# A change to a kernel

A Trainium2 kernel in raw Bass for eight cores. Each change is traced through the code before it is run; then its result is given, and at the end why.

## The inputs

From the reference program:

~~~python
kernel_name = 'mk_macaron_d1_jaxref_2048_f2dcb5'
~~~

The reference program's inputs, by name, type and shape, before any split over the cores:

~~~text
L0_attn_x: float32 [16, 2048, 2048]
L0_attn_q_kernel: float32 [2048, 2048]
L0_attn_k_kernel: float32 [2048, 512]
L0_attn_v_kernel: float32 [2048, 512]
L0_attn_out_kernel: float32 [2048, 2048]
L0_ffn_in_gamma: float32 [2048]
L0_ffn_in_beta: float32 [2048]
L0_ffn_agg_w: float32 [2048, 2048]
L0_ffn_agg_b: float32 [2048]
L0_ffn_pn_gamma: float32 [2048]
L0_ffn_pn_beta: float32 [2048]
L0_ffn_d1_w: float32 [2048, 8192]
L0_ffn_d1_b: float32 [8192]
L0_ffn_d2_w: float32 [8192, 2048]
L0_ffn_d2_b: float32 [2048]
L0_ffn_bc_w: float32 [2048, 2048]
L0_ffn_bc_b: float32 [2048]
L0_ffn_gate_w: float32 [2048, 2048]
L0_ffn_gate_b: float32 [2048]
L0_ffn_out_gamma: float32 [2048]
L0_ffn_out_beta: float32 [2048]
~~~

## The kernel

This version passes the check below. Parts that the changes do not touch are left out, as marked.

~~~python
import math
from contextlib import ExitStack
import numpy as np
import concourse.bass as bass
import concourse.mybir as mybir
from concourse.bass_utils import run_bass_kernel_spmd
F32 = mybir.dt.float32
BF16 = mybir.dt.bfloat16
AF = mybir.ActivationFunctionType
ALU = mybir.AluOpType
AX = mybir.AxisListType.X
TWO_PI = 2.0 * math.pi
TWO_PI_A = 6.28125
TWO_PI_B = float(np.float32(TWO_PI - TWO_PI_A))
TWO_PI_C = float(np.float32(TWO_PI - TWO_PI_A - TWO_PI_B))
PI_LO = float(np.nextafter(np.float32(math.pi), np.float32(0)))
ROUND = 12582912.0
INV_FREQ = (np.float32(1.0) / np.power(np.float32(10000.0), np.arange(0, 128, 2, dtype=np.float32)
                                       / np.float32(128))).astype(np.float32)
S, T, D, HF, HD, NH, NKV, KSTEPS = 2, 2048, 2048, 8192, 128, 16, 4, 4
G = NH // NKV
KT = D // 128
TT = T // 128
NT = S * TT
KVW = NKV * HD
EXP_SHIFT = 16.0
NB = NT // 4
NU = NB * NH
NJ = NU * 8
# ... lines 30 to 36 stand in the diff
RING = (6, 4)
GATE_FROM = 12
GATE_LAST = 112
KEPT = range(18, 32)
PART = len(KEPT) // 2
def block(L):
    if L < 8:
        return "agg", 0, L
    if L >= NBLK - 8:
        return "bc", 0, L - (NBLK - 8)
    ks, i = divmod(L - 8, 64)
    return ("d1", ks, i) if i < 32 else ("d2", ks, i - 32)
def cast_block(f, L):
    return f == 0 and L >= NBLK - 8
def kept(f, L):
    stage, ks, i = block(L)
    return KEPT.index(i) if f == 0 and stage == "d2" and ks and i in KEPT else None
def chain_steps():
    idle = [("idle",)] * 2
    def norm(key, turn):
        yield ("stats", key)
        yield from idle
        yield ("mean", key)
        yield ("dev", key)
        yield ("norm", key)
        if turn is not None:
            yield from idle
            yield ("turn", turn)
            yield ("copy", turn)
            yield from idle
    yield from norm("x", None)
    yield from norm("in", 0)
    for L in range(NBLK):
        stage, ks, i = block(L)
        if stage == "d1" and i == 0:
# ... lines 72 to 107 left out
    out, before = {}, {}
# ... lines 109 to 144 left out
def thought_uses():
    for f in range(2):
        turned = "TA"[f]
        for step in STEPS[f]:
            if step[0] == "lout":
                yield ("acc", f, "last"), "A", "v"
            elif step[0] == "mean":
                yield ("ls", f, step[1]), "A", "v"
            elif step[0] == "turn":
                yield ("tr", f, step[1]), turned, "v"
            elif step[0] == "turnh":
                yield ("h", f, step[1], step[2]), turned, "v"
            elif step[0] == "block":
# ... lines 158 to 160 left out
                elif stage != "d1" and i == 0:
# ... lines 162 to 165 left out
    filled, emptied, before, last, n = {}, {}, {}, {}, {"v": 0, "a": 0}
# ... lines 167 to 170 left out
        before[key] = last.get(bank)
# ... lines 172 to 174 left out
def gate_chunks():
    out, q, total = [], 0, NT * 4
    for L in range(NBLK):
        if L < GATE_FROM:
            upto = 0
        elif L < FIRST:
# ... lines 181 to 206 left out
def acc_done(J):
    u, j = divmod(J, 8)
    return u * 8 + max(j, 1)
def build_nc():
# ... lines 211 to 218 left out
    for name, shape in [
        ("qk", [D, NH * HD]), ("kk", [D, KVW]), ("vk", [D, KVW]), ("ok", [NH * HD, D]),
# ... lines 221 to 233 left out
    vd = dint("vd", [S, NKV, 128, TT, HD], BF16)
    sgd = dint("sgd", [S, T, D], BF16)
    gwv, qkv_, kkv, vkv, okv = (w[k].rearrange("(a p) n -> p a n", p=128)
                                for k in ("gw", "qk", "kk", "vk", "ok"))
    def rows_of(t, n):
        return t[n // TT, (n % TT) * 128:(n % TT) * 128 + 128, :]
# ... lines 240 to 249 left out
    with ExitStack() as st:
# ... lines 251 to 294 left out
        wbig = sb("wbig", [128, KT, D], BF16)
# ... lines 296 to 332 left out
        with ExitStack() as sc:
# ... lines 334 to 336 left out
            cosT = sb2("cosT", [128, TT, 64])
            sinT = sb2("sinT", [128, TT, 64])
            wkv = sb2("wkv", [128, KT, 2 * KVW], BF16)
# ... lines 340 to 346 left out
            vq = sb2("vq", [128, NKV, 4, HD], BF16)
# ... lines 348 to 352 left out
            with ExitStack() as sc2:
                def sb2t(n, s, d=F32):
                    return sc2.enter_context(nc.sbuf_tensor(n, s, d))
                ang, rnd, red, pos = (sb2t(n, [128, TT, 64])[:, :, :] for n in ("ang", "rnd", "red", "pos"))
            qk = sb2("qkb", [128, 2, D + KVW], BF16)
# ... lines 358 to 360 left out
        with ExitStack() as sc:
# ... lines 362 to 365 left out
            with ExitStack() as sc2:
                kr = sc2.enter_context(nc.sbuf_tensor("kr", [128, 2, T], BF16))
                vr = sc2.enter_context(nc.sbuf_tensor("vr", [128, 2, TT, HD], BF16))
# ... lines 369 to 399 left out
        d_wb = sem("d_wb")
# ... lines 401 to 403 left out
        d_gw = [sem(f"d_gw{i}") for i in range(4)]
# ... lines 405 to 437 left out
        d_wkv = sem("d_wkv")
# ... lines 439 to 443 left out
        d_vs = sem("d_vs")
# ... lines 445 to 456 left out
        a_pj = sem("a_pj")
# ... lines 458 to 513 left out
        def home(f, L):
# ... lines 515 to 518 left out
            if i < 8:
                return wbig[:, 2 * i:2 * i + 2, :]
# ... lines 521 to 535 left out
        def to_block(chain):
            while True:
                step = next(chain)
                if step[0] == "block":
                    stage, ks, i = block(step[1])
                    if stage == "d1" and i % 8 == 7:
                        next(chain)
                    return
        def tile_at(n):
            s, qb = BLOCKS[n // 4]
            return s * TT + qb * 4 + TILES[n % 4]
# ... lines 547 to 556 left out
        def prog_sync():
# ... lines 558 to 568 left out
            def thought(f):
# ... lines 570 to 597 left out
                def load_last_kv(g):
                    s, kv = divmod(g, NKV)
# ... lines 600 to 602 left out
                    e.dma_start(t["win"][:, g % 3, 1, :], vd[s, kv].rearrange("p i d -> p (i d)")).then_inc(
# ... lines 604 to 607 left out
                else:
                    for s in range(S):
                        e.dma_start(t["win"][:, 3, s, :], qd[s * TT + TT - 1].rearrange(
# ... lines 611 to 613 left out
                for step in STEPS[f]:
# ... lines 615 to 617 left out
                    elif step[0] == "lred":
# ... lines 619 to 621 left out
                    elif step == ("copy", 0):
                        e.wait_ge(v_tn, f * 6 + 1)
                        load_norm(f, ("png", "pnb"))
                    elif step[0] == "block":
                        if f == 0 and step[1] + 4 < FIRST:
                            load_units(step[1] + 4)
                        if f == 0 and 8 <= step[1] + 2 < FIRST:
                            store(step[1] + 2)
                        for L in LOADS_AT[f][step[1]]:
                            load(L)
                    yield step
            def store_sig(n):
                e.wait_ge(v_sg, n + 1)
                e.dma_start(rows_of(sgd, n), sg[:, n % 2, :]).then_inc(d_sg[n % 2], 16)
            def ffn1():
                e.wait_ge(g_zero, 2)
                load_last(0, x_in)
                load_norm(0, ("ing", "inb"))
                chain = thought(0)
                for L in range(NBLK):
                    to_block(chain)
                    for q in GATE[L]:
                        n, c = divmod(q, 4)
                        if c == 1 and n:
                            store_sig(n - 1)
                        if q == NT * 4 - 1:
                            store_sig(NT - 1)
                for i in range(2):
                    e.wait_ge(d_sg[i], 16 * (NT // 2))
            def proj():
                def load(n):
                    sl = n % 3
                    if n >= 3:
                        e.wait_ge(a_l1, n - 2)
                        e.wait_ge(d_x1[sl], 16 * (n // 3))
                    e.dma_start(x2t[:, sl, :], rows_of(x_in, n)).then_inc(d_xa[sl], 16)
                    if n >= 2:
                        e.wait_ge(v_x1, n - 1)
                    e.dma_start(sg2[:, n % 2, :], rows_of(sgd, n)).then_inc(d_sl[n % 2], 16)
# ... lines 661 to 666 stand in the diff
                    e.dma_start(qd[m], qT[:, :, :]).then_inc(d_qs, 16)
                    if m % 4 == 3:
# ... lines 669 to 683 stand in the diff
                        store_x1(n + 2)
                    if n:
                        store_qkv(n - 1)
                e.wait_ge(d_qs, 16 * NT)
                e.wait_ge(d_ks, 16 * (NT // 4))
                e.wait_ge(d_vs, 16 * (NT // 4))
                for i in range(3):
                    e.wait_ge(d_x1[i], 16 * len(range(i, NT, 3)))
            def attend():
                def load_group(g):
                    b, kv = divmod(g, NKV)
                    s, qb = BLOCKS[b]
                    n0 = s * TT + qb * 4
                    sl = g % 2
                    if g >= 2:
                        e.wait_ge(p_s, (g - 1) * 64)
                    e.dma_start(kr[:, sl, :], kd[s, kv]).then_inc(d_k[sl], 16)
                    e.dma_start(qr[:, sl, :, :, :].rearrange("d n h t -> d n (h t)"),
                                qd[n0:n0 + 4, :, kv * 4:kv * 4 + 4, :].rearrange(
                                    "n d h t -> d n (h t)")).then_inc(d_q[sl], 16)
                    if g >= 2:
                        e.wait_ge(p_pv, (g - 1) * 32)
                    e.dma_start(vr[:, sl, :, :], vd[s, kv]).then_inc(d_v[sl], 16)
                def load_x(n):
                    if n >= 2:
                        e.wait_ge(d_xo[n % 2], 16 * (n // 2))
                    e.dma_start(xa[:, n % 2, :], rows_of(xs1, tile_at(n))).then_inc(d_xr[n % 2], 16)
                def store_x(n):
                    e.wait_ge(v_op, 4 * n + 4)
                    e.dma_start(rows_of(xs2, tile_at(n)), xa[:, n % 2, :]).then_inc(d_xo[n % 2], 16)
                def load_piece(q):
                    c, t = divmod(q, 4)
                    if q == 8:
                        e.wait_ge(p_s, 2 * NJ)
                        e.wait_ge(p_pv, NJ)
                    elif q < 8 and q % 4 == 0:
# ... lines 720 to 732 stand in the diff
                        load_group(g + 1)
                    if i == 4 and g >= 5:
                        store_x(g - 5)
                        if g - 3 < NT - 4:
                            load_x(g - 3)
                    if J >= CHAIN_FROM:
                        next(chain, None)
                store_x(NT - 5)
                for _ in chain:
                    pass
                arrive(e)
                for q in range(16):
                    load_piece(q)
            def last_out_and_ffn2():
                def store_piece(q):
                    c, t = divmod(q, 4)
                    e.wait_ge(v_op, 4 * (NT - 4) + q + 1)
                    e.dma_start(rows_of(xs2, tile_at(NT - 4 + t))[:, c * 512:(c + 1) * 512], piece(q)).then_inc(
                        d_to, 16)
                def load(n):
                    sl = n % 6
                    if n == 3:
                        e.wait_ge(d_to, 256)
                    if n >= 6:
                        e.wait_ge(d_y[sl], 16 * (n // 6))
                    e.dma_start(x4[sl], rows_of(xs2, n)).then_inc(d_x4[sl], 16)
                def store(n):
                    e.wait_ge(v_y, n + 1)
                    e.dma_start(rows_of(y_out, n), x4[n % 6]).then_inc(d_y[n % 6], 16)
                for n in range(3):
                    load(n)
                for q in range(16):
                    store_piece(q)
                for n in range(NT + 3):
# ... lines 767 to 779 left out
        def prog_pool():
# ... lines 781 to 791 left out
            for i, c in enumerate((HD / D, 1.0 / KVW, HD * 1e-6, 1e-6)):
# ... lines 793 to 811 left out
            def thought(f):
                t = spaces[f]
                def load(L):
                    if not cast_block(f, L):
                        return
                    slot, ld, val = win_sem(f, L)
                    wait_slot(e, f, L)
                    e.dma_start(home(f, L), block_fp32(L)).then_inc(ld, 16)
                i = 0
                for step in STEPS[f]:
                    if step[0] == "dev":
                        i += 1
                        e.wait_ge(v_ve, f * 6 + i)
                        e.tensor_tensor(t["tq"][:, 2:3], t["tq"][:, 1:2], pw[:, 0:1],
                                        ALU.pow).then_inc(g_tr, 1)
                    elif step[0] == "block":
                        for L in LOADS_AT[f][step[1]]:
                            load(L)
                    yield step
            def load_out(g, b):
                e.dma_start(g[:, :], w["outg"][None, :].broadcast_to([128, D])).then_inc(d_out, 16)
                e.dma_start(b[:, :], w["outb"][None, :].broadcast_to([128, D])).then_inc(d_out, 16)
            def gate_ln(n):
                e.wait_ge(v_st, n + 1)
                if n:
                    e.wait_ge(g_ln, n)
                rsqrt(mv[:, n % 2, 1:2], mv[:, n % 2, 0:1], sA[:, n, 0:1], sA[:, n, 1:2], 1e-5, g_ln)
            def ffn1():
                zero_consts(0)
                chain = thought(0)
                e.dma_start(gbrow[:, :], w["gb"][None, :]).then_inc(d_gb, 16)
                load_out(gOB1, bOB1)
                for L in range(NBLK):
                    to_block(chain)
                    if L == 0:
                        for c in range(4):
                            e.dma_start(wbig[:, :, c * 512:(c + 1) * 512],
                                        gwv[:, :, c * 512:(c + 1) * 512]).then_inc(d_gw[c], 16)
                    if L == GATE_FROM:
                        gate_ln(0)
                        gate_ln(1)
                    for q in GATE[L]:
                        n, c = divmod(q, 4)
# ... lines 855 to 861 stand in the diff
                for j in range(64):
                    e.memset(freq[:, j:j + 1], float(INV_FREQ[j])).then_inc(g_tab, 1)
                e.iota(pos, pattern=[[128, TT], [0, 64]], base=0, channel_multiplier=1,
                       allow_small_or_imprecise_dtypes=True).then_inc(g_tab, 1)
                def copy_outer(i):
                    m, q = divmod(i, 4)
                    rows = slice(q * 512, (q + 1) * 512)
                    e.dma_start(outer[m, rows, :], w["bcw" if m else "aggw"][rows, :]).then_inc(d_outer, 16)
                def ln_out(n):
                    sl = n % 2
                    e.wait_ge(v_u2, n + 1)
                    if n:
                        e.wait_ge(g_l1, n)
                    if n >= 2:
                        e.wait_ge(a_v, n - 1)
                    rsqrt(mv2[:, sl, 1:2], mv2[:, sl, 0:1], lnr2[:, sl, 0:1], lnr2[:, sl, 1:2], 1e-6, g_l2)
                def ln_att(n):
                    sl = n % 2
                    e.wait_ge(v_s1, n + 1)
                    e.wait_ge(g_l2, n + 1)
                    if n >= 2:
                        e.wait_ge(a_l1, n - 1)
                    rsqrt(mv[:, sl, 1:2], mv[:, sl, 0:1], lnr[:, sl, 0:1], lnr[:, sl, 1:2], 1e-5, g_l1)
                ln_out(0)
                ln_att(0)
                ln_out(1)
                ln_att(1)
                ln_out(2)
                for n in range(NT):
                    sl = n % 2
                    if n + 2 < NT:
                        ln_att(n + 2)
                    if n + 3 < NT:
                        ln_out(n + 3)
# ... lines 896 to 906 left out
            def ffn2_last():
# ... lines 908 to 918 left out
                for c in range(4):
# ... lines 920 to 923 left out
                    e.dma_start(wbig[:, :, c * 512:(c + 1) * 512],
# ... lines 925 to 935 left out
            e.dma_start(wbig[:, :, :], okv[:, :, :]).then_inc(d_wb, 16)
            chain = thought(1)
            for J in range(CHAIN_FROM, NJ):
                next(chain, None)
            for _ in chain:
# ... lines 941 to 945 left out
        def prog_act():
# ... lines 947 to 950 left out
            def thought(f):
                t = spaces[f]
                if f == 0:
                    cast(0)
                    cast(1)
                for step in STEPS[f]:
                    if f == 0 and step[0] == "block" and step[1] + 2 < FIRST:
                        cast(step[1] + 2)
                    if step[0] == "lscore":
                        g = step[1]
                        e.wait_ge(p_lscore, g + 1)
                        e.activation(t["hb"][:, g * 64:g * 64 + 64], banks[f][0][:, (g % 2) * 64:(g % 2) * 64 + 64],
                                     AF.Exp, bias=-EXP_SHIFT, scale=1.0).then_inc(a_lexp, 1)
                    elif step[0] == "gelu":
                        _, ks, cb = step
                        e.wait_ge(p_u, PU["d1", f, ks, cb])
                        if (ks, cb) != (0, 0):
                            e.wait_ge(p_u, PU["h", f, ks - (cb == 0), (cb - 1) % 4])
                        e.activation(t["hb"][:, :], banks[f][0][:, :], AF.Gelu).then_inc(a_u, 1)
                    yield step
# ... lines 971 to 981 left out
                if n + 2 < NT:
                    load_x(n + 2)
            def ffn1():
                load_x(0)
                load_x(1)
                chain = thought(0)
                for L in range(NBLK):
                    to_block(chain)
                    if L == GATE_FROM:
                        normalise(0)
                    for q in GATE[L]:
                        n, c = divmod(q, 4)
                        if c == 0 and n + 1 < NT:
                            normalise(n + 1)
                        e.wait_ge(p_g, q + 1)
                        if c == 0 and n >= 2:
                            e.wait_ge(d_sg[n % 2], 16 * (n // 2))
                        e.activation(sg[:, n % 2, c * 512:(c + 1) * 512], pg[q % 4][:, :], AF.Tanh,
                                     scale=0.5).then_inc(a_th, 1)
            def proj():
                def out_norm(n):
                    sl = n % 2
                    e.wait_ge(g_l2, n + 1)
                    e.activation(sg2[:, sl, :], uu[:, :], AF.Identity, bias=lnr2[:, sl, 1:2],
                                 scale=lnr2[:, sl, 0:1]).then_inc(a_v, 1)
                def att_norm(n):
                    sl = n % 2
                    e.wait_ge(g_l1, n + 1)
                    if n:
                        e.wait_ge(p_trq, TRQ["x1", n - 1])
                    if n >= 2:
                        e.wait_ge(a_ss, 2 * n - 2)
                    e.activation(xn2[:, :], x2t[:, n % 3, :], AF.Identity, bias=lnr[:, sl, 1:2],
                                 scale=lnr[:, sl, 0:1]).then_inc(a_l1, 1)
# ... lines 1016 to 1022 stand in the diff
                    b = pt[(TRQ[key] - 1) % 4]
                    e.activation(dst, b[:, 0:width * 128].rearrange("p (a b) -> p a b", b=128),
                                 AF.Identity).then_inc(a_tr, 1)
                def empty_qk(m):
                    if m:
                        e.wait_ge(d_qs, 16 * m)
                    for h in range(2):
                        empty(("q%d" % h, m), qT[:, h * 8:h * 8 + 8, :], 8)
                    if m >= 4 and m % 4 == 0:
                        e.wait_ge(d_ks, 16 * (m // 4))
                    empty(("k", m), kq[:, :, (m % 4) * 128:(m % 4) * 128 + 128], 4)
                out_norm(0)
                att_norm(0)
                out_norm(1)
                out_norm(2)
                e.wait_ge(v_sin, 1)
                e.activation(sinT[:, :, :], red, AF.Sin).then_inc(a_tab, 1)
                e.wait_ge(v_cos, 1)
                e.activation(cosT[:, :, :], ang, AF.Sin).then_inc(a_tab, 1)
                e.wait_ge(a_tab, 2)
                for n in range(NT + 1):
                    sl = n % 2
                    if n < NT:
                        if n >= 2:
                            e.wait_ge(p_trq, TRQ["k", n - 2])
                        take(n, 0)
                        if n + 1 < NT:
                            att_norm(n + 1)
                        take(n, 1)
                        take(n, 2)
                        take(n, 3)
                        take(n, 4)
                        e.wait_ge(a_pj, n * 6 + 5)
                        if n >= 2:
                            e.wait_ge(g_rms, n - 1)
                        if n:
                            e.wait_ge(a_ss, 2 * n)
                        e.wait_ge(p_trq, TRQ["x1", min(n + 1, NT - 1)])
                        e.activation(xn2[:, :], qk[:, sl, 0:D], AF.Square,
                                     accum_out=ssq[:, sl, 0:1]).then_inc(a_ss, 1)
# ... lines 1063 to 1070 stand in the diff
                        c = n * 6 + 5
                        e.wait_ge(p_pj, c + 1)
                        if n >= 4 and n % 4 == 0:
# ... lines 1074 to 1079 stand in the diff
                    if u:
                        e.wait_ge(a_rc, u)
                        e.wait_ge(v_enc, u)
                    e.activation(rc[:, :], pM[u % 2][:, :], AF.Ln).then_inc(a_ls, 1)
                    e.wait_ge(a_ls, u + 1)
                    e.activation(rc[:, :], rc[:, :], AF.Exp, scale=-1.0).then_inc(a_rc, 1)
                chain = thought(1)
                for J in range(NJ):
                    for i in range(2):
                        kt = 2 * J + i
                        e.wait_ge(p_s, kt + 1)
                        if J >= 4 and i == 0:
                            e.wait_ge(p_pv, J - 3)
                            e.wait_ge(v_acc, acc_done(J - 4))
                        e.activation(pP[:, J % 4, i * 512:(i + 1) * 512], pS[kt % 3][:, :], AF.Exp,
                                     bias=-EXP_SHIFT, scale=1.0).then_inc(a_ex, 1)
                    if J % 8 == 5 and J >= 8:
                        invert(J // 8 - 1)
                    if J >= CHAIN_FROM:
                        next(chain, None)
                invert(NU - 1)
                for _ in chain:
                    pass
            def ffn2_last():
                def normalise(n):
                    e.wait_ge(g_ln4, n + 1)
                    if n >= 2:
                        e.wait_ge(p_x4, 2 * (n - 1))
                    e.activation(xn4[:, n % 2, :], x4[n % 6], AF.Identity, bias=sA[:, n, 1:2],
                                 scale=sA[:, n, 0:1]).then_inc(a_ln4, 1)
                def out_norm(n):
                    e.wait_ge(g_l4, n + 1)
                    e.activation(sg4[n % 4], u4[:, n % 2, :], AF.Identity, bias=lnr2[:, n % 2, 1:2],
                                 scale=lnr2[:, n % 2, 0:1]).then_inc(a_v4, 1)
                normalise(0)
# ... lines 1115 to 1138 left out
        def prog_dve():
# ... lines 1140 to 1161 left out
            def spread(f, dst):
                for i in range(8):
                    s, j = divmod(i, 4)
# ... lines 1165 to 1174 left out
            def thought(f):
# ... lines 1176 to 1194 left out
                for step in STEPS[f]:
# ... lines 1196 to 1198 left out
                    if kind == "lred":
                        seq(e.memset(t["tfm"][:, :, :, :], 0.0))
                        e.wait_ge(a_lexp, 2 * NKV)
                        e.tensor_reduce(ta[:, 0:32].rearrange("p (g h) -> p g h", h=4),
                                        t["hb"][:, :].rearrange("p (g i h) -> p g h i", i=TT, h=4), AX,
# ... lines 1204 to 1206 left out
                    elif kind == "lquot":
# ... lines 1208 to 1213 left out
                    elif kind == "ladd":
                        e.wait_ge(d_con, 160 * f + 96)
                        add_up(("acc", f, "last"))
                    elif kind == "stats":
                        if key == "x":
                            e.wait_ge(d_con, 160 * f + 96)
                        elif key != "in":
# ... lines 1221 to 1225 left out
                    elif kind == "dev":
# ... lines 1227 to 1232 left out
                    elif kind == "norm":
# ... lines 1234 to 1242 left out
                    elif kind == "copy":
# ... lines 1244 to 1246 left out
                    elif kind == "copyh":
# ... lines 1248 to 1251 left out
                    elif kind == "last":
                        add_up(("acc", f, KSTEPS - 1))
                        e.tensor_copy(t["tnb"][:, :], th).then_inc(v_tn, 1)
                    elif kind == "out":
# ... lines 1256 to 1263 left out
            def ffn1():
                build_sel(0)
                build_bsel(bsel1)
                chain = thought(0)
# ... lines 1268 to 1283 left out
                for L in range(NBLK):
                    to_block(chain)
# ... lines 1286 to 1289 left out
                    for q in GATE[L]:
                        n, c = divmod(q, 4)
# ... lines 1292 to 1301 left out
                for _ in chain:
# ... lines 1303 to 1305 left out
            def tables():
                e.wait_ge(g_tab, 65)
                fb = freq[:, :].unsqueeze(1).broadcast_to([128, TT, 64])
# ... lines 1309 to 1321 left out
            def proj():
                def mix(n):
                    sl = n % 2
                    e.wait_ge(d_sl[sl], 16 * (n // 2 + 1))
                    seq(e.tensor_tensor(sg2[:, sl, :], sg2[:, sl, :], bcB1[:, n // TT, :], ALU.mult))
# ... lines 1327 to 1352 left out
                def rope(n, i):
                    sl, it = n % 2, n % TT
                    src = qk[:, sl, 0:D] if i == 0 else qk[:, sl, D:D + KVW]
# ... lines 1356 to 1360 left out
                    e.tensor_scalar(cosR[:, i, 0:64], cosT[:, it, :], r, None, ALU.mult)
                    e.tensor_scalar(cosR[:, i, 64:128], cosT[:, it, :], r, None, ALU.mult)
                    e.tensor_scalar(sinR[:, i, 0:64], sinT[:, it, :], r, -1.0, ALU.mult, ALU.mult)
                    seq(e.tensor_scalar(sinR[:, i, 64:128], sinT[:, it, :], r, None, ALU.mult))
# ... lines 1365 to 1395 left out
            def project_out(i):
                n, c = divmod(i, 4)
# ... lines 1398 to 1408 left out
            def attend():
                build_sel(1)
                chain = thought(1)
                def add_pair(J):
                    u, j = divmod(J, 8)
# ... lines 1414 to 1429 left out
                def normalise(u):
                    b, h = divmod(u, NH)
# ... lines 1432 to 1437 left out
                for u in range(NU + 1):
                    for j in range(8):
# ... lines 1440 to 1445 left out
                        if u < NU and u * 8 + j >= CHAIN_FROM:
                            next(chain, None)
                for _ in chain:
                    pass
            def ffn2_last():
# ... lines 1451 to 1462 left out
                def mix(n):
# ... lines 1464 to 1466 left out
                    seq(e.tensor_tensor(sg4[sl], sg4[sl], bcB4[:, n // TT, :], ALU.mult))
# ... lines 1468 to 1479 left out
                for i in range(16):
# ... lines 1481 to 1484 left out
                    elif 2 <= i < 10:
                        next(rows)
                    elif i == 10:
                        next(rows, None)
                        in_stats(0)
                    elif i == 11:
                        in_stats(1)
                    elif i == 12:
                        halve_out(1, gOB4, bOB4)
                    elif i == 14:
# ... lines 1495 to 1512 left out
        def prog_pe():
            e = nc.tensor
            def thought(f):
                t = spaces[f]
                acc_bank, turn_bank = banks[f]
                ls = tn = 0
                def turn(key, src):
                    wait_emptied(e, BEFORE[key])
                    for i in range(4):
                        q = e.transpose(turn_bank[:, i * 128:(i + 1) * 128], src[:, i * 128:(i + 1) * 128],
                                        ident[:, :])
                    q.then_inc(p_u, 1)
                e.wait_ge(v_sel, f + 1)
                for step in STEPS[f]:
                    kind, key = step[0], step[1] if len(step) > 1 else None
                    if kind == "lscore":
                        s, kv = divmod(key, NKV)
                        if key == 0:
                            e.wait_ge(d_lq, 32)
                        else:
                            e.wait_ge(a_lexp, key)
                        e.wait_ge(d_lkv[key % 3], 32 * (key // 3 + 1))
                        ql = t["win"][:, 3, s, :].rearrange("d (h t) -> d h t", t=128)
                        for i in range(TT):
                            c = (key % 2) * 64 + i * 4
                            q = e.matmul(acc_bank[:, c:c + 4], t["win"][:, key % 3, 0, i * 128:(i + 1) * 128],
                                         ql[:, kv * 4:kv * 4 + 4, 127], start=True, stop=True)
                        q.then_inc(p_lscore, 1)
                    elif kind == "lvalue":
                        e.wait_ge(a_lexp, key + 1)
                        for i in range(TT):
                            c = key * 64 + i * 4
                            q = e.matmul(acc_bank[:, 128 + key * 4:132 + key * 4],
                                         t["win"][:, key % 3, 1, i * 128:(i + 1) * 128], t["hb"][:, c:c + 4],
                                         start=(i == 0), stop=(i == TT - 1))
                        q.then_inc(p_lval, 1)
                    elif kind == "lsum":
                        e.wait_ge(v_last, 2)
                        e.matmul(acc_bank[:, 192:224], ones1[:, :], t["tnb"][:, 0:32], start=True,
# ... lines 1552 to 1558 stand in the diff
                                q = e.matmul(acc_bank[32 * j:32 * j + 32, :], enc[:, h, :],
                                             wbig[:, h, j * 512:(j + 1) * 512], start=(h == 0),
                                             stop=(h == NH - 1), tile_position=(0, 32 * j))
                        q.then_inc(p_u, 1)
                    elif kind == "mean":
                        ls += 1
                        e.wait_ge(v_ls, f * 6 + ls)
                        wait_emptied(e, BEFORE["ls", f, key])
                        e.matmul(acc_bank[:, 0:2], t["avg"][:, :], t["tmv"][:, :], start=True,
                                 stop=True).then_inc(p_u, 1)
                    elif kind == "turn":
                        tn += 1
                        e.wait_ge(v_tn, f * 6 + tn)
                        turn(("tr", f, key), t["tnb"])
                    elif kind == "turnh":
                        _, ks, cb = step
                        e.wait_ge(a_u, EMPTIED["d1", f, ks, cb][1])
                        turn(("h", f, ks, cb), t["hb"])
                    elif kind == "block":
                        L = step[1]
                        stage, ks, i = block(L)
                        per = {"d1": 8, "d2": 32, "agg": 8, "bc": 8}[stage]
                        use = (("d1", f, ks, i // 8) if stage == "d1" else
                               ("acc", f, ks if stage == "d2" else stage))
                        if i % per == 0:
                            wait_emptied(e, BEFORE[use])
                            if stage == "d2":
                                e.wait_ge(v_u, EMPTIED["h", f, ks, 3][1])
                            elif stage != "d1" or i == 0:
                                e.wait_ge(v_u, EMPTIED["tr", f, {"agg": 0, "d1": ks + 1, "bc": 5}[stage]][1])
                        if (f, L) in WIN:
                            slot, ld, val = win_sem(f, L)
                            e.wait_ge(ld, val)
                        elif ks == 1 and kept(f, L) is not None and kept(f, L) % PART == 0:
                            e.wait_ge(d_kept[kept(f, L) // PART], 16 * PART)
                        rows = home(f, L)
                        for a in range(2):
                            if f == 0 and L < FIRST:
                                e.wait_ge((v_cast, a_cast)[a], L + 1)
                            kt = (i % per) * 2 + a
                            if stage == "d2":
                                lhs = t["t2fm"][:, kt // 16, kt % 4, (kt // 4) % 4, :]
                            else:
                                lhs = t["tfm"][:, kt % 4, kt // 4, :]
                            for j in range(4):
                                q = e.matmul(acc_bank[32 * j:32 * j + 32, :], lhs,
                                             rows[:, a, j * 512:(j + 1) * 512],
                                             start=(kt == 0), stop=False, tile_position=(0, 32 * j))
# ... lines 1607 to 1617 left out
            def spread(f, bsel):
                e.wait_ge(v_bsel, f + 1)
                e.wait_ge(v_u, EMPTIED["acc", f, "bc"][1])
                for i in range(8):
                    s, j = divmod(i, 4)
# ... lines 1623 to 1626 left out
            def gate(pg, xfm, gbrow, n, c, p_done, a_emptied):
# ... lines 1628 to 1630 left out
                for kt in range(KT):
                    e.matmul(pg[q % 4][:, :], xfm[:, n % 2, kt, :], wbig[:, kt, c * 512:(c + 1) * 512],
                             start=(kt == 0), stop=False)
                e.matmul(pg[q % 4][:, :], ones1[0:1, :], gbrow[0:1, c * 512:(c + 1) * 512], start=False,
                         stop=True).then_inc(p_done, 1)
            def ffn1():
                chain = thought(0)
# ... lines 1638 to 1647 left out
                for L in range(NBLK):
                    to_block(chain)
                    if L == GATE_FROM:
                        turn_x(0)
                        e.wait_ge(d_gb, 16)
                    for q in GATE[L]:
                        n, c = divmod(q, 4)
                        if n == 0:
                            e.wait_ge(d_gw[c], 16)
                        if c == 0:
                            e.wait_ge(v_x, 2 * n + 2)
                        gate(pg, xfm, gbrow, n, c, p_g, a_th)
                        if c == 1 and n + 1 < NT:
                            turn_x(n + 1)
                for _ in chain:
                    pass
                for _ in spread(0, bsel1):
                    pass
            def proj():
                def turn(key, src, width):
                    i = TRQ[key] - 1
                    if i >= 4:
                        by, val = TURNED[TURNS[i - 4]]
                        e.wait_ge(v_tr if by == "v" else a_tr, val)
                    for j in range(width):
                        q = e.transpose(pt[i % 4][:, j * 128:(j + 1) * 128], src[:, j * 128:(j + 1) * 128],
                                        ident[:, :])
                    q.then_inc(p_trq, 1)
                def turn_x(n):
                    e.wait_ge(a_l1, n + 1)
                    for h in range(2):
                        turn(("x%d" % h, n), xn2[:, h * 1024:(h + 1) * 1024], 8)
                def turn_qk(n):
                    e.wait_ge(v_rope, n + 1)
                    for h in range(2):
                        turn(("q%d" % h, n), qk[:, n % 2, h * 1024:(h + 1) * 1024], 8)
                    turn(("k", n), qk[:, n % 2, D:D + KVW], 4)
                def chunk(n, i):
# ... lines 1686 to 1704 stand in the diff
                        chunk(n, i)
                    if n + 1 < NT:
# ... lines 1707 to 1715 stand in the diff
                c, t = divmod(r, 4) if b == NB - 1 else (r % 4, r // 4)
                t = TILES[t]
# ... lines 1718 to 1724 stand in the diff
                    e.wait_ge(a_rc, min(i + 15, NU))
                for kk in (2 * j, 2 * j + 1):
                    q = e.matmul(pM[i % 2][:, :], encT[:, b % 2, kk, t * 128:(t + 1) * 128],
                                 wbig[:, kk, c * 512:(c + 1) * 512], start=(kk == 0), stop=(kk == NH - 1))
                if j == 7:
                    q.then_inc(p_op, 1)
            def attend():
                def scores(kt):
                    u, i = divmod(kt, TT)
                    g, h = divmod(u, 4)
                    sl = g % 2
                    if i == 0 and h == 0:
                        e.wait_ge(d_k[sl], 16 * (g // 2 + 1))
                        e.wait_ge(d_q[sl], 16 * (g // 2 + 1))
                    if kt >= 3:
                        e.wait_ge(a_ex, kt - 2)
                    e.matmul(pS[kt % 3][:, :], kr[:, sl, i * 128:(i + 1) * 128], qr[:, sl, :, h, :],
                             start=True, stop=True).then_inc(p_s, 1)
                def values(J):
                    u, j = divmod(J, 8)
                    g, h = divmod(u, 4)
                    sl = g % 2
                    if j == 0 and h == 0:
                        e.wait_ge(d_v[sl], 16 * (g // 2 + 1))
                    if j == 0 and u >= 2:
                        e.wait_ge(v_enc, u - 1)
                    e.wait_ge(a_ex, 2 * J + 2)
                    for i in range(2):
                        kt = 2 * j + i
                        q = e.matmul(pO[u % 2][:, :], vr[:, sl, kt, :], pP[:, J % 4, i * 512:(i + 1) * 512],
                                     start=(kt == 0), stop=(kt == TT - 1))
                    q.then_inc(p_pv, 1)
                def key_sum(u):
                    e.wait_ge(v_acc, (u + 1) * 8)
# ... lines 1759 to 1764 left out
                chain = thought(1)
                for J in range(NJ):
                    u, j = divmod(J, 8)
# ... lines 1768 to 1775 left out
                    if J >= CHAIN_FROM:
                        next(chain, None)
# ... lines 1778 to 1780 left out
                for _ in chain:
                    pass
            def ffn2_last():
# ... lines 1784 to 1794 left out
                for i in range(16):
# ... lines 1796 to 1799 left out
                    elif 2 <= i < 10:
                        next(rows)
                    elif i == 14:
# ... lines 1803 to 1851 left out
~~~

## The check

Each version is built for the chip and then run in the instruction-level simulator with its race detector on. The run must end, and the outputs must be finite and agree with the reference within bounds. A version can fail by a data race, a semaphore race, a deadlock, NaN or inf, wrong values, a read of memory that it has not written, or a refusal by the build. The simulator fills memory that was never written with NaN and refuses most reads of bytes that still belong to an earlier tile. The race detector takes semaphore waits and drains, with what follows from them, as order. Queue order serves between TensorE's matmuls and transposes, except in the row-tile case below; on another engine it does not order a compute instruction's write after an earlier compute instruction's read, whatever the distance. It also counts as data races, when nothing orders them, two engines on one PSUM bank and 32-partition quadrant, reads included; two matmuls from different row tiles of one tiling mode into one bank and quadrant; and two Pool instructions in which different Q7 cores both read or both write the same 16 partitions, the cores being counted from each operand's start partition. A wait on an engine's compute instruction covers its earlier compute instructions. Most reads of SBUF or PSUM bytes last written under another tensor's name are refused, padding included.

## Change 1, to the kernel above

~~~diff
--- before.py
+++ after.py
@@ -30,7 +30,7 @@
 LAG = 2
 BLOCKS = ((0, 3), (1, 3), (0, 0), (0, 1), (0, 2), (1, 0), (1, 1), (1, 2))
 TILES = (3, 0, 1, 2)
-CHAIN_FROM = 16
+CHAIN_FROM = 48
 NBLK = 8 + KSTEPS * 64 + 8
 FIRST = 72
 NW = (4, 4)
@@ -661,6 +661,12 @@
                 def store_x1(n):
                     e.wait_ge(v_x1, n + 1)
                     e.dma_start(rows_of(xs1, n), x2t[:, n % 3, :]).then_inc(d_x1[n % 3], 16)
+                def store_v(m):
+                    s, it = divmod(m, TT)
+                    if m % 4 == 3:
+                        e.wait_ge(a_pj, 6 * m + 6)
+                        e.dma_start(vd[s, :, :, it - 3:it + 1, :].rearrange("k p i d -> p k (i d)"),
+                                    vq[:, :, :, :].rearrange("p k i d -> p k (i d)")).then_inc(d_vs, 16)
                 def store_qkv(m):
                     s, it = divmod(m, TT)
                     e.wait_ge(a_tr, TURNED["q1", m][1])
@@ -669,15 +675,14 @@
                         e.wait_ge(a_tr, TURNED["k", m][1])
                         e.dma_start(kd[s, :, :, (it - 3) * 128:(it + 1) * 128].rearrange(
                             "k d t -> d k t"), kq[:, :, :]).then_inc(d_ks, 16)
-                        e.wait_ge(a_pj, 6 * m + 6)
-                        e.dma_start(vd[s, :, :, it - 3:it + 1, :].rearrange("k p i d -> p k (i d)"),
-                                    vq[:, :, :, :].rearrange("p k i d -> p k (i d)")).then_inc(d_vs, 16)
                 load(0)
                 load(1)
                 store_x1(0)
                 load(2)
                 store_x1(1)
                 for n in range(NT + 1):
+                    if n:
+                        store_v(n - 1)
                     if n + 3 < NT:
                         load(n + 3)
                     if n + 2 < NT:
@@ -720,13 +725,14 @@
                         e.wait_ge(d_xo[q // 4], 16 * ((NT - 4) // 2))
                     e.dma_start(piece(q), rows_of(xs1, tile_at(NT - 4 + t))[:, c * 512:(c + 1) * 512]).then_inc(
                         d_tr[c], 16)
+                load_group(0)
+                chain = thought(1)
+                next(chain)
                 e.wait_ge(g_zero, 4)
                 load_last(1, xs1)
                 load_norm(1, ("ing", "inb"))
-                load_group(0)
                 load_x(0)
                 load_x(1)
-                chain = thought(1)
                 for J in range(NJ):
                     g, i = divmod(J, 32)
                     if i == 0 and g + 1 < NB * NKV:
@@ -855,7 +861,9 @@
                         if c == 0 and n + 2 < NT:
                             gate_ln(n + 2)
                 e.wait_ge(p_win, 8 + 64 * (KSTEPS - 1) + 32 + KEPT[7] + 1)
-                e.dma_start(wbig[:, :, :], qkv_[:, :, :]).then_inc(d_wb, 16)
+                for c in range(4):
+                    e.dma_start(wbig[:, :, c * 512:(c + 1) * 512],
+                                qkv_[:, :, c * 512:(c + 1) * 512]).then_inc(d_gw[c], 16)
             def proj():
                 e.dma_start(wkv[:, :, 0:KVW], kkv[:, :, :]).then_inc(d_wkv, 16)
                 e.dma_start(wkv[:, :, KVW:2 * KVW], vkv[:, :, :]).then_inc(d_wkv, 16)
@@ -1016,7 +1024,7 @@
                 def take(n, i):
                     c = n * 6 + i
                     e.wait_ge(p_pj, c + 1)
-                    col = D if i == 0 else (i - 1) * 512
+                    col = i * 512
                     e.activation(qk[:, n % 2, col:col + 512], pj[c % 4][:, :], AF.Identity).then_inc(a_pj, 1)
                 def empty(key, dst, width):
                     e.wait_ge(p_trq, TRQ[key])
@@ -1063,8 +1071,6 @@
                         e.wait_ge(a_ss, 2 * n + 1)
                         e.activation(xn2[:, 0:KVW], qk[:, sl, D:D + KVW], AF.Square,
                                      accum_out=ssq[:, sl, 1:2]).then_inc(a_ss, 1)
-                    if n:
-                        empty_qk(n - 1)
                     if n + 3 < NT:
                         out_norm(n + 3)
                     if n < NT:
@@ -1074,6 +1080,8 @@
                             e.wait_ge(d_vs, 16 * (n // 4))
                         e.activation(vq[:, :, n % 4, :], pj[c % 4][:, :].rearrange("p (k d) -> p k d", d=HD),
                                      AF.Identity).then_inc(a_pj, 1)
+                    if n:
+                        empty_qk(n - 1)
             def attend():
                 def invert(u):
                     e.wait_ge(p_sum, u + 1)
@@ -1552,7 +1560,7 @@
                                  stop=True).then_inc(p_lval, 1)
                     elif kind == "lout":
                         e.wait_ge(v_last, 4)
-                        e.wait_ge(d_wb, 32)
+                        e.wait_ge(d_wb, 16)
                         enc = t["tfm"][:, :, :, :].rearrange("p a b c -> p (a b) c")
                         for h in range(NH):
                             for j in range(4):
@@ -1686,19 +1694,19 @@
                     c = n * 6 + i
                     if c >= 4:
                         e.wait_ge(a_pj, c - 3)
+                    if n == 0 and i < 4:
+                        e.wait_ge(d_gw[i], 32)
+                    elif n == 0 and i == 4:
+                        e.wait_ge(d_wkv, 32)
                     for kt in range(KT):
-                        if i == 0:
-                            wt = wkv[:, kt, 0:KVW]
-                        elif i == 5:
-                            wt = wkv[:, kt, KVW:2 * KVW]
+                        if i < 4:
+                            wt = wbig[:, kt, i * 512:(i + 1) * 512]
                         else:
-                            wt = wbig[:, kt, (i - 1) * 512:i * 512]
+                            wt = wkv[:, kt, (i - 4) * KVW:(i - 3) * KVW]
                         q = e.matmul(pj[c % 4][:, :], xf2[:, n % 2, kt, :], wt, start=(kt == 0),
                                      stop=(kt == KT - 1))
                     q.then_inc(p_pj, 1)
                 turn_x(0)
-                e.wait_ge(d_wkv, 32)
-                e.wait_ge(d_wb, 16)
                 for n in range(NT):
                     e.wait_ge(v_tr, TURNED["x1", n][1])
                     for i in range(3):
@@ -1707,9 +1715,9 @@
                         turn_x(n + 1)
                     chunk(n, 3)
                     chunk(n, 4)
+                    chunk(n, 5)
                     if n:
                         turn_qk(n - 1)
-                    chunk(n, 5)
                 turn_qk(NT - 1)
             def project_out(i, j):
                 b, r = divmod(i, 16)
@@ -1718,7 +1726,7 @@
                 if r == 0:
                     e.wait_ge(v_enc, b * 16 + 2 * j + 2)
                 if j == 0 and i == 0:
-                    e.wait_ge(d_wb, 32)
+                    e.wait_ge(d_wb, 16)
                 if j == 0 and i >= 2:
                     e.wait_ge(v_op, i - 1)
                 if j == 0:
~~~

### Trace

**Step 1. Hunks in order.**
- `CHAIN_FROM` goes from 16 to 48 on every engine's attend loop.
- Sync `proj`: the `vd` store moves out of `store_qkv` into `store_v`, called first in each trip (`vq`, `a_pj`, `d_vs`).
- Sync `attend`: `load_group(0)`, `thought(1)` and one `next(chain)` precede the `g_zero` wait, `load_last` and `load_norm`.
- Pool `ffn1`: the `qkv_` load into `wbig` becomes four column DMAs on `d_gw[c]` instead of one on `d_wb`.
- ACT `take`: `col = i * 512`.
- ACT `proj`: `empty_qk(n - 1)` moves behind `out_norm(n+3)` and the value eviction.
- PE `lout`: `d_wb` 32 becomes 16.
- PE `chunk`: order is q0..q3, k, v, with waits on `d_gw[i]` 32 and `d_wkv` 32.
- PE `proj`: `chunk(n,5)` comes before `turn_qk(n-1)`.
- PE `project_out`: `d_wb` 32 becomes 16.

**Step 2. Weights and columns.** Does each chunk land where its readers expect? Chunks 0 to 3 use `wbig[:, kt, i*512:(i+1)*512]` and are taken to columns 0, 512, 1024, 1536. Chunk 4 uses `wkv[:, kt, 0:512]` and goes to column 2048, which is `D`. Chunk 5 uses `wkv[:, kt, 512:1024]` and goes to `vq`. `rope` reads `0:D` and `D:D+KVW`, and the squares read the same ranges. Square waits `a_pj` at 6n+5, which covers chunks 0 to 4 in either order. All q and k columns are present.

**Step 3. `d_gw` reused.** Can the wait for 16 and the wait for 32 be confused? The first four DMAs take each semaphore to 16, and PE waits for that at n = 0 of the gate. The second DMAs follow Pool's `wait_ge(p_win, 8 + 192 + 32 + 25 + 1)` = 258, raised by PE on block 257. PE's gate waits lie at or before block 112 by `GATE_LAST`, earlier on PE's queue. The second increment is therefore ordered after the wait for 16, and 32 can come only from both complete DMAs. The DMA page of the Trainium skill warns about two DMAs in flight on one semaphore; here the first has landed before the second is issued.

**Step 4. Overwriting `wbig`.** Readers before the new load are the gate matmuls and the kept blocks; `home` puts eight of them in `wbig`. `KEPT[7]` is 25, and block 257 is ks = 3, i = 25, the last use of the eighth. A wait on it covers earlier PE reads. The four writes hit disjoint columns.

**Step 5. `d_wb` counts.** Printed increments on `d_wb` were the qkv load and the okv load, hence 32. Only okv remains, and both printed waits now ask for 16. The waits before the okv load are left out, but the last q chunk is now earlier in `p_pj` (index 3, not 4), so a count that covered it before covers it still.

**Step 6. PE waits in `chunk`.** At n = 0, i = 0..3 each wait `d_gw[i]`, and i = 4 waits `d_wkv`, which also serves i = 5. Later trips follow on the same engine. Banks stay `c % 4`; chunk c waits `a_pj` at c-3. Chunk (0,4) waits 1, so take(0,0) has emptied bank 0. Chunk (0,5) waits 2. Chunk (1,3), c = 9, waits 6, the value eviction of n = 0. ACT still evicts in rising c.

**Step 7. Does the new ACT/PE order deadlock?** Trip n on ACT is: take 0, `att_norm(n+1)`, takes 1..4, the Squares, `out_norm(n+3)`, value eviction, `empty_qk(n-1)`. The value eviction needs chunk (n,5), which PE now issues before `turn_qk(n-1)`, waiting only `a_pj` 6n+2. Had PE kept the turn first, its waits would still be for older evictions. `turn_qk(n-1)`: the turns before q0(n-1) are x1(n+1), x0(n+1), k(n-2), q1(n-2), so q0 needs q1(n-2) emptied and q1 needs k(n-2), both at the end of ACT trip n-1. k(n-1) needs x0(n+1), emptied by the other engine named in `TURNED`. Next trip x1(n+2) needs q0(n-1), emptied at the end of ACT trip n; PE's chunks (n+1,0..2) need `a_pj` at most 6n+5. No cycle so far.

**Step 8. Does `out_norm(n+3)` depend on something now behind it?** It waits `g_l2` n+4, from `ln_out(n+3)`, needing `v_u2` n+4 and hence sync's `load(n+3)`. Sync reaches that in trip n after `store_qkv(n-2)` of trip n-1, whose `a_tr` comes from the end of ACT trip n-1. `load(n+3)` waits `a_l1` n+1, given in ACT trip n-1. Could DVE need x(n+2) first? That turn needs `att_norm(n+2)`, in ACT trip n+1, and the earlier order also had `out_norm(n+3)` ahead of that. DVE's own order is left out.

**Step 9. `store_v`.** ACT at n = 4 waits `d_vs` 16 before overwriting `vq`. Left inside `store_qkv(3)`, the store would stand behind `a_tr` of q1(3), which ACT now produces after that wait. That would be a cycle. In `store_v(3)`, at the head of sync trip 4, it waits only `a_pj` 24, the value eviction of n = 3, in ACT trip 3. Sync reaches trip 4 once `store_qkv(2)` has been served by the end of ACT trip 3. n = 8 and 12 repeat this with 48 and 72. The last, `store_v(15)`, waits 96, the final count; the closing `d_vs` wait is 64, met by four stores.

**Step 10. `qT` and `kq` reuse.** `empty_qk(m)` waits `d_qs` 16m. The store of m-1 is issued in sync trip m, needing `a_tr` from ACT trip m; `empty_qk(m)` runs in trip m+1. At m = 4, `d_ks` 16 comes from the store of m = 3, same trip. In sync trip 5 nothing precedes this but loads met by earlier work. ACT trip 16 runs `empty_qk(15)` alone.

**Step 11. Buffer `qk`.** take(n,0) waits `TRQ["k", n-2]`, the last turn of slot n%2, on PE. The turn order is unchanged, so `TRQ` and `TURNED` still match.

**Step 12. `CHAIN_FROM` = 48.** NU = 128, NJ = 1024, so 976 slots remain for the chain, and each engine drains the rest. All printed users name the constant. PE, ACT, DVE and Pool shift together.

**Step 13. Sync's early `next(chain)`.** It runs the thought's preamble and its first step. Printed loads go to `win` from `vd` and `qd`, whose stores sync itself awaited at the end of `proj` (`d_qs`, `d_ks`, `d_vs`). The `win` bytes and `kr`/`qr` are now written before `wait_ge(g_zero, 4)`. Is that wait what orders them against proj's readers of the same space? The phase entry of sync is left out, so this cannot be closed from a printed line. A first step that waited on PE's chain would stall sync before `load_group(1)`, which PE needs at J = 32. The visible branches `lred`, `copy` and `block` are not the first step; lines 615 to 617 are left out. `d_con` increments come from `load_last` and `load_norm`, whose mutual order is unchanged.

**Step 14. Weighing.** Every printed count agrees: `d_gw` 32, `d_wb` 16, `d_vs`, `a_pj`, the columns and the turns. The riskiest new access is sync's early write to `win` and `kr`, for which only unseen phase lines could fail; the riskiest order, the value store, is closed by `e.wait_ge(a_pj, 6 * m + 6)` standing in `store_v`. The forecast is a pass.

Verdict before the run: it passes the check (chance of passing: 77 in 100).

### Result

The version passed the check. It also gave the right result on a Trainium2 chip.

## Why change 1 passed

A near version deadlocked:

~~~text
DeadlockException: Deadlock detected!
simulate(): machine quiescent with 5 timeline(s) still parked — deadlock:
  Core 0: ACT waits for SP, SP waits for ACT.
  Core 0: ACT is stuck at I-5307 (EventSemaphore, just before kernel.py:1076): d_vs (Sem178) is 0 and must be >= 16. SP I-1140 (DMACopy, kernel.py:673) would add 16, but comes 5 instructions after I-1135, where SP is stuck; 7 more instructions would add to it.
  Core 0: SP is stuck at I-1135 (EventSemaphore, just before kernel.py:667): a_tr (Sem195) is 9 and must be >= 11. ACT I-5311 (Activation, kernel.py:1027) would add 1, but comes 4 instructions after I-5307, where ACT is stuck; 86 more instructions would add to it.
[cut]
~~~

From that version to this one:

~~~diff
--- before.py
+++ after.py
@@ -662,4 +662,10 @@
                     e.wait_ge(v_x1, n + 1)
                     e.dma_start(rows_of(xs1, n), x2t[:, n % 3, :]).then_inc(d_x1[n % 3], 16)
+                def store_v(m):
+                    s, it = divmod(m, TT)
+                    if m % 4 == 3:
+                        e.wait_ge(a_pj, 6 * m + 6)
+                        e.dma_start(vd[s, :, :, it - 3:it + 1, :].rearrange("k p i d -> p k (i d)"),
+                                    vq[:, :, :, :].rearrange("p k i d -> p k (i d)")).then_inc(d_vs, 16)
                 def store_qkv(m):
                     s, it = divmod(m, TT)
@@ -670,7 +676,4 @@
                         e.dma_start(kd[s, :, :, (it - 3) * 128:(it + 1) * 128].rearrange(
                             "k d t -> d k t"), kq[:, :, :]).then_inc(d_ks, 16)
-                        e.wait_ge(a_pj, 6 * m + 6)
-                        e.dma_start(vd[s, :, :, it - 3:it + 1, :].rearrange("k p i d -> p k (i d)"),
-                                    vq[:, :, :, :].rearrange("p k i d -> p k (i d)")).then_inc(d_vs, 16)
                 load(0)
                 load(1)
@@ -679,4 +682,6 @@
                 store_x1(1)
                 for n in range(NT + 1):
+                    if n:
+                        store_v(n - 1)
                     if n + 3 < NT:
                         load(n + 3)
~~~

The weak spot is the value buffer `vq` at ACT trip n = 4. Before overwriting it, ACT runs `e.wait_ge(d_vs, 16 * (n // 4))`, so it needs the `vd` store of m = 3. The change also moves `empty_qk(n - 1)` behind that wait, so `empty_qk(3)` raises `a_tr` only afterwards. In the kernel before the change, `empty_qk(n - 1)` stood ahead of it, which is what let the store sit in `store_qkv`.

The near version kept the store there, behind `e.wait_ge(a_tr, TURNED["q1", m][1])`. Its message shows the cycle. ACT I-5307 wants `d_vs` 16 and sees 0; SP I-1135 wants `a_tr` 11 and sees 9. Nine is three turns for each of m = 0 to 2, and eleven is q1 of m = 3. The store I-1140 comes 5 instructions after SP's stop, and ACT I-5311, which adds to `a_tr`, comes 4 after ACT's.

In this version `store_v(3)` opens sync trip 4 and waits only `e.wait_ge(a_pj, 6 * m + 6)`, that is 24, reached by the value eviction of ACT trip 3. The store therefore no longer depends on `a_tr` of m = 3. The rule comes from the code and the message: each engine's queue stops at its unmet wait, so two queues must not each hold the other's increment behind one.

The trace in hindsight. The forecast was right. Step 9 decided it and named the cycle that the near run shows.

False parts (`NT` is S * TT = 32; the slip over sync trip 5 in step 10 does not come from that):
- Step 9: "The last, `store_v(15)`, waits 96" and "64, met by four stores". The last is `store_v(31)`, waiting 192; the closing wait is 128, met by eight. The message's one store and "7 more" agree.
- Step 10: "ACT trip 16 runs `empty_qk(15)` alone". It is trip 32 and `empty_qk(31)`. "In sync trip 5 nothing precedes this but loads": the `qd` and `kd` stores of m = 3 are in trip 4, and `store_v(3)` and `store_x1(6)` precede them too.
- Step 14 repeats the check of `d_vs` on these counts.

Steps 5, 8 and 13 rested partly on left-out lines. The pass settles step 13's early-write doubt for this build.

To carry over. When an engine's eviction is moved behind a wait for a store, check that the storing queue does not reach that store only after a wait for the moved eviction; walk the first trip on which the buffer is reused, and derive the trip count from the constants.
